# A change to a kernel

A Trainium2 kernel in Tile. Each change is traced through the code before it is run; then its result is given, and at the end why.

## The inputs

From the reference program:

~~~python
kernel_name = 'mk_adj_preln_d2_adj_64_eb52b3'
_drawn_inputs = setup_inputs
def setup_inputs(seed: int = 0):
    np.random.seed(seed)
    _w = jnp.asarray
    def _rec_inputs():
        import jax
        import jax.numpy as jnp
        _gk = jax.random.key(seed)
        x = -0.006082 + 1.001 * jax.random.normal(jax.random.fold_in(_gk, 1), (128, 128, 64), jnp.float32)
        _a = jax.random.bernoulli(jax.random.fold_in(_gk, 2), 0.0625, (128, 128, 128))
        _a = jnp.logical_or(_a, jnp.swapaxes(_a, -1, -2))
        _a = jnp.logical_or(_a, jnp.eye(128, dtype=bool))
        _af = _a.astype(jnp.float32)
        _af = _af * jax.random.uniform(jax.random.fold_in(_gk, 3), (128, 128, 128), jnp.float32, 0.05, 4.42607)
        adj = _af
        return x, adj
    x, adj = _rec_inputs()
    def _L0_gnn_setup():
        import jax, jax.numpy as jnp
        import numpy as np
        key = jax.random.key(seed)
        ks = jax.random.split(key, 6)
        B, N, F, H, O = (2, 512, 64, 192, 64)
        x = jax.random.normal(ks[0], (B, N, F), dtype=jnp.float32)
        adj = jax.random.normal(ks[1], (B, N, N), dtype=jnp.float32)
        W1 = jax.random.normal(ks[2], (2 * F, H), dtype=jnp.float32) * (1.0 / np.sqrt(2 * F))
        b1 = jax.random.normal(ks[3], (H,), dtype=jnp.float32) * 0.02
        W2 = jax.random.normal(ks[4], (H, O), dtype=jnp.float32) * (1.0 / np.sqrt(H))
        b2 = jax.random.normal(ks[5], (O,), dtype=jnp.float32) * 0.02
        return {'x': x, 'adj': adj, 'W1': W1, 'b1': b1, 'W2': W2, 'b2': b2}
    _L0_gnn_all = _L0_gnn_setup()
    _L0_gnn_in = {k: v for k, v in _L0_gnn_all.items() if k in ('W1', 'b1', 'W2', 'b2', )}
    del _L0_gnn_all
    def _L1_gnn_setup():
        import jax, jax.numpy as jnp
        import numpy as np
        B, N, F_IN, F_OUT = (32, 2048, 64, 64)
        key = jax.random.key(seed)
        k1, k2, k3 = jax.random.split(key, 3)
        vertices = jax.random.normal(k1, (B, N, F_IN), dtype=jnp.float32)
        g_mat = jax.random.uniform(k2, (B, N, N), dtype=jnp.float32)
        W = jax.random.normal(k3, (F_OUT, F_IN), dtype=jnp.float32) * (1.0 / np.sqrt(F_IN))
        return {'vertices': vertices, 'g_mat': g_mat, 'W': W}
    _L1_gnn_all = _L1_gnn_setup()
    _L1_gnn_in = {k: v for k, v in _L1_gnn_all.items() if k in ('W', )}
    del _L1_gnn_all
    return {
        "x": x,
        "adj": adj,
        "L0_gnn_W1": _L0_gnn_in["W1"],
        "L0_gnn_b1": _L0_gnn_in["b1"],
        "L0_gnn_W2": _L0_gnn_in["W2"],
        "L0_gnn_b2": _L0_gnn_in["b2"],
        "L1_gnn_W": _L1_gnn_in["W"],
    }
def setup_inputs(seed=0):
    import zlib
    import numpy as np
    out = dict(_drawn_inputs(seed))
    spreads = {}
    factors = {}
    for name, (base, spread) in spreads.items():
        noise = np.random.default_rng([zlib.crc32(name.encode()), seed]).standard_normal(out[name].shape)
        drawn = base * np.exp(spread * noise) if base else spread * noise
        out[name] = jnp.asarray(drawn.astype(out[name].dtype))
    for name, factor in factors.items():
        out[name] = (out[name] * factor).astype(out[name].dtype)
    return out
~~~

## The kernel

This version passes the check below. Parts that the changes do not touch are left out, as marked.

~~~python
from contextlib import ExitStack
import concourse.bass as bass
import concourse.tile as tile
from concourse import mybir
from concourse.masks import make_identity
# ... lines 6 to 11 stand in the diff
AX = mybir.AxisListType
PSUM = bass.MemoryType.PSUM
BIG = 128.0
def dense_path(tc, x, adj, W1, b1, W2, b2, W, out):
    nc = tc.nc
    B, N, F = x.shape
    H = W1.shape[1]
    O = W2.shape[1]
    P = 128
    HC = H // 2
    NJ = 4
    EPS = 1e-5
    with ExitStack() as ctx:
        const = ctx.enter_context(tc.tile_pool(name="dconst", bufs=1))
        work = ctx.enter_context(tc.tile_pool(name="dwork", bufs=2))
        ps = ctx.enter_context(tc.tile_pool(name="dps", bufs=2, space=PSUM))
        ident = const.tile([P, P], F32, tag="dident", name="dident")
        make_identity(nc, ident)
        eps = const.tile([P, 1], F32, tag="deps", name="deps")
        nc.gpsimd.memset(eps, EPS)
        wa = const.tile([F, H], F32, tag="dwa", name="dwa")
        wb = const.tile([F, H], F32, tag="dwb", name="dwb")
        w2 = const.tile([HC, 2, O], F32, tag="dw2", name="dw2")
        b1c = const.tile([HC, 2], F32, tag="db1", name="db1")
        b2s = const.tile([P, O], F32, tag="db2", name="db2")
        wl = const.tile([O, F], F32, tag="dwl", name="dwl")
        wlt = const.tile([F, O], F32, tag="dwlt", name="dwlt")
        nc.sync.dma_start(wa, W1[0:F, :])
        nc.sync.dma_start(wb, W1[F : 2 * F, :])
        nc.sync.dma_start(w2, W2.rearrange("(c h) o -> h c o", h=HC))
        nc.sync.dma_start(b1c, b1.rearrange("(c h) -> h c", h=HC))
        nc.sync.dma_start(b2s, b2.unsqueeze(0).to_broadcast([P, O]))
        nc.sync.dma_start(wl, W)
        pw = ps.tile([F, O], F32, tag="dsm", name="dpw")
        nc.tensor.transpose(pw, wl, ident[0:O, 0:O])
        nc.vector.tensor_copy(wlt, pw)
        def norm(src, tag):
            sm = work.tile([P, 1], F32, tag="dsmm", name=f"dsm{tag}")
            nc.vector.tensor_reduce(sm, src, AX.X, ALU.add)
# ... lines 51 to 65 left out
        with tc.For_i(0, B, 1) as b:
# ... lines 67 to 84 left out
            for c in range(2):
# ... lines 86 to 97 left out
                hm.append(work.tile([HC, N], F32, tag=f"dhm{c}", name=f"dhm{c}"))
            for jb in range(N // NJ):
# ... lines 100 to 109 left out
                js = slice(jb * NJ, (jb + 1) * NJ)
# ... lines 111 to 140 left out
def kernel_body(
# ... lines 142 to 145 left out
    W1: bass.AP,
    b1: bass.AP,
# ... lines 148 to 151 left out
):
    nc = tc.nc
    def mm(*args, **kw):
        return tc.keep_in_program_order(nc.tensor.matmul(*args, **kw))
    def tp(*args, **kw):
        return tc.keep_in_program_order(nc.tensor.transpose(*args, **kw))
    class Engine:
        held = True
        def __init__(self, engine):
            self.engine = engine
        def __getattr__(self, name):
            f = getattr(self.engine, name)
            def call(*args, **kw):
                ins = f(*args, **kw)
                return tc.keep_in_program_order(ins) if Engine.held else ins
            return call
    vec, act, pool, sp = (Engine(e) for e in (nc.vector, nc.scalar, nc.gpsimd, nc.sync))
    B, N, F = x.shape
    H = W1.shape[1]
    O = W2.shape[1]
    P = 128
    G = 4
    NG = B // G
    D = 6
    E = 128
    Q = 4
    QN = N // Q
    JH = 64
# ... lines 180 to 186 stand in the diff
    ovf = flag.tile([P, G], F32, tag="ovf", name="ovf")
    vec.memset(ovf, 0.0)
    ovi = flag.tile([1, 1], I32, tag="ovi", name="ovi")
    with ExitStack() as main:
        const = main.enter_context(tc.tile_pool(name="const", bufs=1))
        loads = main.enter_context(tc.tile_pool(name="loads", bufs=2))
        grp = main.enter_context(tc.tile_pool(name="grp", bufs=2))
        one = main.enter_context(tc.tile_pool(name="one", bufs=1))
        tmp = main.enter_context(tc.tile_pool(name="tmp", bufs=2))
        ps_g = main.enter_context(tc.tile_pool(name="ps_g", bufs=3, space=PSUM))
        ps_m = main.enter_context(tc.tile_pool(name="ps_m", bufs=2, space=PSUM))
        def gtile(name):
            return ps_g.tile([P, 2, 512], F32, tag="g", name=name)
        def mtile(name):
            return ps_m.tile([P, 512], F32, tag="m", name=name)
        eps = const.tile([P, 1], F32, tag="eps", name="eps")
        pool.memset(eps, EPS)
        first = const.tile([P, 1], F32, tag="first", name="first")
        act.activation(first, eps, AF.Sqrt)
        w2bd = const.tile([P, 2, O], F32, tag="w2bd", name="w2bd")
        vec.memset(w2bd, 0.0)
        wl1 = const.tile([P, P], F32, tag="wl1", name="wl1")
        vec.memset(wl1, 0.0)
        ident = const.tile([P, P], F32, tag="ident", name="ident")
        make_identity(nc, ident)
        id64 = const.tile([P, 4], F32, tag="id64", name="id64")
        vec.tensor_tensor(id64, ident[:, 0:4], ident[:, F : F + 4], ALU.add)
        ones = const.tile([P, P], F32, tag="ones", name="ones")
        pool.memset(ones, 1.0)
        oneb = const.tile([P, P], BF16, tag="oneb", name="oneb")
        vec.memset(oneb, 1.0)
        upper = const.tile([P, P], F32, tag="upper", name="upper")
        pool.affine_select(
            upper, ones, pattern=[[1, P]], base=0, channel_multiplier=-1,
            compare_op=ALU.is_gt, fill=0.0,
# ... lines 222 to 258 stand in the diff
        w2a = const.tile([C0, O], F32, tag="w2a", name="w2a")
        w2h = const.tile([C0, O], F32, tag="w2h", name="w2h")
        wl1t = const.tile([P, P], F32, tag="wl1t", name="wl1t")
        b2s = const.tile([P, O], F32, tag="b2s", name="b2s")
        b1c = const.tile([P, 1], F32, tag="b1c", name="b1c")
        bias = const.tile([P, H + O], F32, tag="bias", name="bias")
# ... lines 265 to 278 stand in the diff
                sp.dma_start(w2bd[s, p, :], W2[C0:H, :])
                sp.dma_start(wl1[s, s], W)
        b1x = tmp.tile([P, P], F32, tag="qj", name="b1x", bufs=1)
        wT = one.tile([P, P], F32, tag="wT", name="wT")
        def weights_a():
            vec.tensor_scalar(w2h, w2a, 0.5, None, ALU.mult)
            vec.tensor_copy(b1x, b1c.to_broadcast([P, P]))
        def weights_b():
            pb = mtile("pb")
# ... lines 288 to 294 stand in the diff
            pc = mtile("pc")
            mm(pc[:, 0:O], wT, w2h, start=True, stop=True)
            return pc
        def weights_c(pc):
            left = bias
            for i in range(3):
                pt = one.tile([P, H + O], BF16, tag=f"bp{i}", name=f"bp{i}")
                vec.tensor_copy(pt, left)
                if i == 0:
                    vec.tensor_scalar(biasp, pt, id64[:, i : i + 1], None, ALU.mult)
                    vec.tensor_copy(wp[:, 2 * H : 2 * H + O], pc[:, 0:O])
                else:
                    vec.scalar_tensor_tensor(
                        biasp, pt, id64[:, i : i + 1], biasp, ALU.mult, ALU.add
                    )
                if i < 2:
                    nxt = one.tile([P, H + O], F32, tag=f"br{i}", name=f"br{i}")
                    vec.tensor_tensor(nxt, left, pt, ALU.subtract)
                    left = nxt
        def weights_d():
            pl = mtile("pl")
# ... lines 316 to 321 stand in the diff
            return t.unsqueeze(axis).to_broadcast(shape)
        def norm_a(src, u):
            st = tmp.tile([P, G, 6], F32, tag="st", name=f"st{u}")
            mv = tmp.tile([P, G, 2], F32, tag="mv", name=f"mv{u}")
            for b in range(G):
                vec.bn_stats(st[:, b, :], src[:, b, :])
            for b in range(G):
                vec.bn_aggr(mv[:, b, :], st[:, b, :])
            return mv
        def norm_b(src, mv, to, u):
            sd = tmp.tile([P, G], F32, tag="sd", name=f"sd{u}")
            sq = act.activation(sd, mv[:, :, 1], AF.Sqrt, bias=eps)
            if u == "a1":
                tc.keep_in_program_order(sq)
            rs = tmp.tile([P, G], F32, tag="rs", name=f"rs{u}")
            vec.reciprocal(rs, sd)
            mr = tmp.tile([P, G], F32, tag="mr", name=f"mr{u}")
            vec.scalar_tensor_tensor(mr, mv[:, :, 0], -1.0, rs, ALU.mult, ALU.mult)
            for b in range(G):
                act.activation(
                    to(b), src[:, b, :], AF.Relu, bias=mr[:, b : b + 1], scale=rs[:, b : b + 1]
                )
        def load(g):
            d = groups[g] = {}
            d["x"] = loads.tile([P, G, F], F32, tag="x", name=f"x{g}", bufs=3)
            sp.dma_start(d["x"], x[g * G : (g + 1) * G].rearrange("b n f -> n b f"))
            d["adj"] = loads.tile([P, G, N], F32, tag="adj", name=f"adj{g}")
            sp.dma_start(d["adj"], adj[g * G : (g + 1) * G].rearrange("b j k -> j b k"))
        def pre_adj(g):
            d = groups[g]
            pt = mtile(f"pt{g}")
            for b in range(G):
                tp(pt[:, b * N : (b + 1) * N], d["adj"][:, b, :], ident)
            d["adjT"] = grp.tile([P, G, N], F32, tag="adjT", name=f"adjT{g}", bufs=3)
# ... lines 356 to 362 stand in the diff
        def pre_norm(g):
            d = groups[g]
            d["h"] = tmp.tile([P, 2, 2, F], F32, tag="h", name=f"h{g}", bufs=1)
            norm_b(d["x"], d["mv"], lambda b: d["h"][:, b % 2, b // 2, :], f"a{g}")
        def pre_rank(g):
            d = groups[g]
            pq = mtile(f"pq{g}")
            mm(
                pq, triq, d["maskT"].rearrange("k b j -> k (b j)"), start=True, stop=True
            )
            d["qs"] = grp.tile([P, G, N], BF16, tag="qs", name=f"qs{g}")
            qf = d["qs"].rearrange("k b j -> k (b j)")
            act.activation(qf, pq, AF.Copy)
            d["ov"] = grp.tile([P, G, N], BF16, tag="ov", name=f"ov{g}")
            vec.tensor_scalar(d["ov"], d["qs"], float(D) + BIG, None, ALU.is_ge)
# ... lines 378 to 417 stand in the diff
            for r in range(2):
                tp(
                    ph[:, r * N : (r + 1) * N],
                    d["h"][:, r].rearrange("n p f -> n (p f)"),
                    ident,
                )
            d["hT"] = tmp.tile([P, 2, N], F32, tag="hT", name=f"hT{g}", bufs=1)
            act.activation(
                d["hT"].rearrange("p r n -> p (r n)"), ph[:, 0 : 2 * N], AF.Copy
            )
        def pre_count(g):
            d = groups[g]
# ... lines 430 to 445 stand in the diff
                d["half"], pd[:, G : 2 * G], -0.5, 0.5, ALU.mult, ALU.add
            )
            d["nb"] = tmp.tile([P, G], BF16, tag="nb", name=f"nb{g}")
            vec.tensor_copy(d["nb"], pd[:, G : 2 * G])
# ... lines 450 to 456 stand in the diff
            for p in range(2):
                s = slice(p * F, (p + 1) * F)
                mm(
                    pp[:, p, 0 : 2 * H + O], d["hT"][s, r], wp[s, :],
                    start=True, stop=False, skip_group_check=True,
                )
            for p in range(2):
                s = slice(p * F, (p + 1) * F)
                mm(
                    pp[:, p, H : 2 * H + O], oneb[s, :], biasp[s, :],
# ... lines 467 to 521 stand in the diff
            mm(pv[:, 0:G], upb, d["nb"], start=True, stop=True)
            mm(pv[:, G : 2 * G], oneb, d["nb"], start=True, stop=True)
            vec.tensor_tensor(ovf, ovf, pv[:, G : 2 * G], ALU.max)
            mid = tmp.tile([P, G], F32, tag="mid", name=f"mid{g}")
            vec.tensor_tensor(mid, d["half"], pv[:, 0:G], ALU.subtract)
            d["et"] = tmp.tile([P, G, E], F32, tag="et", name=f"et{g}", bufs=1)
            for b in range(G):
                act.activation(d["et"][:, b, :], iov, AF.Abs, bias=mid[:, b : b + 1])
        def pre_place(g):
            d = groups[g]
            pj = mtile(f"pj{g}")
            for b in range(G):
                mm(
                    pj[:, b * N : (b + 1) * N], d["ov"][:, b, :], trib,
                    start=b == 0, stop=False, skip_group_check=True,
                )
            mm(
# ... lines 539 to 545 stand in the diff
            for b in range(G):
# ... lines 547 to 560 stand in the diff
        def pre_edge_d(g):
            d = groups[g]
            pg = mtile(f"pgq{g}")
            for b in range(G):
                mm(
# ... lines 566 to 572 stand in the diff
        def edge_x(g, r):
            d = groups[g]
            if r == 0:
                d["X"] = grp.tile([P, G, H], F32, tag="X", name=f"X{g}", bufs=1)
            px = mtile(f"px{g}_{r}")
# ... lines 578 to 591 stand in the diff
            for p in range(2):
                bs = slice(2 * p, 2 * p + 2)
                pool.tensor_tensor(
                    d["hs"][:, bs], d["hm0"][:, 0, bs], d["hm0"][:, 1, bs], ALU.add
                )
        def edge_sum(g):
            d = groups[g]
            ph = mtile(f"pe0{g}")
            for b in range(G):
# ... lines 601 to 610 stand in the diff
                d["u0"], ph.rearrange("h (b j) -> h b j", b=G), d["hs"], ALU.add
            )
        def edge_sum1(g):
            d = groups[g]
            ph = mtile(f"pe1{g}")
            for i, (l, m) in enumerate((("X", "RT"), ("z", None))):
                for b in (0, 2, 1, 3):
                    p, r = b // 2, b % 2
                    mm(
                        ph[p * C1 : (p + 1) * C1, r * N : (r + 1) * N], d[l][:, b, C0:H],
                        d[m][:, b, :] if m else mident, start=i + r == 0, stop=i == 1,
                        skip_group_check=True,
                    )
            d["u1"] = tmp.tile([P, 2, N], F32, tag="u1", name=f"u1{g}", bufs=1)
            vec.tensor_tensor(
                d["u1"], ph[:, 0 : 2 * N].rearrange("h (r j) -> h r j", r=2), d["hm1"], ALU.add
            )
        def post0(g):
            d = groups[g]
            py = mtile(f"py{g}")
            d["py"] = py
            for p in range(2):
                s = slice(p * O, (p + 1) * O)
                mm(
                    py[s, 0 : 2 * N], w2h,
                    d["u0"][:, 2 * p : 2 * p + 2].rearrange("h r j -> h (r j)"),
                    start=True, stop=False, skip_group_check=True,
                )
            w = w2bd.rearrange("h p o -> h (p o)")
            mm(
                py[:, 0 : 2 * N], w, d["u1"].rearrange("h r j -> h (r j)"),
                start=False, stop=True, skip_group_check=True,
            )
            d["ys"] = tmp.tile([P, 2, N], F32, tag="ys", name=f"ys{g}", bufs=1)
            act.activation(
                d["ys"].rearrange("p r j -> p (r j)"), py[:, 0 : 2 * N], AF.Copy
            )
        def post1(g):
            d = groups[g]
            pt = mtile(f"pty{g}")
            for r in range(2):
                tp(pt[:, r * N : (r + 1) * N], d["ys"][:, r], ident)
            d["x1"] = grp.tile([P, G, F], F32, tag="x1", name=f"x1{g}")
            vec.tensor_tensor(
# ... lines 655 to 657 left out
                ALU.add,
            )
            d["mv"] = norm_a(d["x1"], f"b{g}")
        def post2(g):
            d = groups[g]
            d["h2"] = tmp.tile([P, G, F], F32, tag="h2", name=f"h2{g}", bufs=1)
            norm_b(d["x1"], d["mv"], lambda b: d["h2"][:, b, :], f"b{g}")
        def post3(g):
            d = groups[g]
            pg = mtile(f"pga{g}")
            for b in (0, 2, 1, 3):
                p, r = b // 2, b % 2
                mm(
                    pg[p * F : (p + 1) * F, r * N : (r + 1) * N], d["h2"][:, b], d["adjT"][:, b],
                    start=True, stop=True,
                )
            d["agg"] = tmp.tile([P, 2, N], F32, tag="agg", name=f"agg{g}", bufs=1)
            act.activation(
                d["agg"].rearrange("p r n -> p (r n)"), pg[:, 0 : 2 * N], AF.Copy
            )
        def post4(g):
            d = groups.pop(g)
            po = mtile(f"po{g}")
            por = po[:, 0 : G * O].rearrange("j (p r o) -> j r p o", p=2, r=2)
            for r in range(2):
                mm(por[:, r], d["agg"][:, r], wl1t, start=True, stop=True)
            ot = tmp.tile([P, G, O], F32, tag="ot", name=f"ot{g}", bufs=1)
            vec.tensor_tensor(
# ... lines 686 to 805 stand in the diff
        weights_a()
        pre_adj(0)
        pre_norm(0)
        pc = weights_b()
# ... lines 810 to 852 stand in the diff
        for t in range(T):
            pieces(BEHIND, t, NG - 1)
        om = one.tile([P, 1], F32, tag="om", name="om")
        vec.tensor_reduce(om, ovf, AX.X, ALU.max)
        vec.tensor_scalar(ovi, om[0:1, :], float(E), None, ALU.is_gt)
    over = nc.values_load(ovi[0:1, 0:1], min_val=0, max_val=1)
    with tc.If(over > 0):
        dense_path(tc, x, adj, W1, b1, W2, b2, W, out)
_INS = ["x", "adj", "L0_gnn_W1", "L0_gnn_b1", "L0_gnn_W2", "L0_gnn_b2", "L1_gnn_W"]
_OUTS = [((128, 128, 64), "float32")]
def kernel(**inputs):
# ... lines 864 to 869 left out
    arrays, args = {}, []
    for name in _INS:
        a = _np.ascontiguousarray(inputs[name])
        arrays[f"in_{name}_dram"] = a
        args.append(nc.dram_tensor(f"in_{name}_dram", a.shape, _mybir.dt.from_np(a.dtype), kind="ExternalInput").ap())
    for i, (shape, dtype) in enumerate(_OUTS):
        dt = _mybir.dt.from_np(_np.dtype(dtype))
        args.append(nc.dram_tensor(f"out_{i}_dram", shape, dt, kind="ExternalOutput").ap())
    with _tile.TileContext(nc) as tc:
        kernel_body(tc, *args)
    r = _run(nc, [arrays], core_ids=[0])
    got = tuple(r.results[0][f"out_{i}_dram"] for i in range(len(_OUTS)))
    return got[0]
~~~

## The check

Each version is built for the chip and then run in the instruction-level simulator with its race detector on. The run must end, and the outputs must be finite and agree with the reference within bounds. A version can fail by a data race, a semaphore race, a deadlock, NaN or inf, wrong values, a read of memory that it has not written, or a refusal by the build. The simulator fills memory that was never written with NaN and refuses most reads of bytes that still belong to an earlier tile. Tile gives a tile its slot at its first write; tiles of one tag take their slots in the order in which the code first writes them, while other ready work may be reordered; a deadlock over slots is found when the kernel is built.

## Change 1, to the kernel above

~~~diff
--- before.py
+++ after.py
@@ -6,6 +6,7 @@
 from concourse._compat import with_exitstack
 F32 = mybir.dt.float32
 BF16 = mybir.dt.bfloat16
+F32R = mybir.dt.float32r
 I32 = mybir.dt.int32
 AF = mybir.ActivationFunctionType
 ALU = mybir.AluOpType
@@ -180,7 +181,8 @@
     ND = D * JH
     C0 = 128
     C1 = H - C0
-    K3 = 3 * QN
+    CA = 2 * H + C1
+    CW = CA + 2 * H
     EPS = 1e-5
     assert N == P and F == 64 and O == F and C1 == 64 and B == NG * G
     flag = ctx.enter_context(tc.tile_pool(name="flag", bufs=1))
@@ -222,37 +224,31 @@
         )
         trib = const.tile([P, P], BF16, tag="trib", name="trib")
         vec.scalar_tensor_tensor(trib, ident, BIG, upper, ALU.mult, ALU.add)
-        triq = const.tile([P, P], BF16, tag="triq", name="triq")
-        vec.memset(triq, 0.0)
+        triq = const.tile([P, P], F32R, tag="triq", name="triq")
+        vec.memset(triq.bitcast(F32), 0.0)
         for q in range(Q):
             s = slice(q * QN, (q + 1) * QN)
             vec.tensor_copy(triq[s, s], trib[s, s])
-        triq3 = tmp.tile([P, Q, 3, QN], BF16, tag="u0", name="triq3", bufs=1)
-        for part in range(3):
-            vec.tensor_copy(
-                triq3[:, :, part], triq.rearrange("p (q j) -> p q j", q=Q)
-            )
         iov = const.tile([P, E], F32, tag="iov", name="iov")
         pool.iota(
             iov, pattern=[[1, E]], base=0, channel_multiplier=0,
             allow_small_or_imprecise_dtypes=True,
         )
-        rks = const.tile([P, D, G * N], BF16, tag="rks", name="rks")
-        for i in range(D):
-            pool.memset(rks[:, i], float(i) + BIG)
         mident = const.tile([P, P], F32, tag="mident", name="mident")
-        identb = const.tile([P, P], BF16, tag="identb", name="identb")
+        identr = const.tile([P, P], F32R, tag="identr", name="identr")
+        oner = const.tile([P, 2], F32R, tag="oner", name="oner")
         id32 = const.tile([P, QN], F32, tag="id32", name="id32")
-        id3 = const.tile([P, QN], BF16, tag="id3", name="id3")
+        id32r = const.tile([P, QN], F32R, tag="id32r", name="id32r")
         upb = const.tile([P, P], BF16, tag="upb", name="upb")
         ioe = const.tile([P, E], F32, tag="ioe", name="ioe")
         def constants():
             vec.tensor_scalar(mident, ident, -1.0, None, ALU.mult)
-            vec.tensor_copy(identb, ident)
+            vec.tensor_copy(identr, ident)
             vec.tensor_reduce(
                 id32, ident.rearrange("p (q j) -> p j q", q=Q), AX.X, ALU.add
             )
-            vec.tensor_copy(id3, id32)
+            vec.tensor_copy(id32r, id32)
+            vec.tensor_copy(oner, ones[:, 0:2])
             vec.tensor_copy(upb, upper)
             vec.tensor_scalar(ioe, iov, BIG, None, ALU.add)
         w1 = const.tile([P, 2, H], F32, tag="w1", name="w1")
@@ -265,14 +261,26 @@
         wp = const.tile([P, 2 * H + O], F32, tag="wp", name="wp")
         wab = wp[:, H : 2 * H]
         biasp = const.tile([P, H + O], BF16, tag="biasp", name="biasp")
+        K0 = (slice(0, C0), slice(C1, H))
+        K1 = (slice(C0, H), slice(0, C1))
+        def halves(p):
+            return ((K0[p], slice(0, C0)), (K1[p], slice(C0, H)))
         def weight_loads():
             act.dma_start(w2a, W2[0:C0, :])
             act.dma_start(b1c, b1[0:C0].unsqueeze(1))
-            act.dma_start(bias[:, 0:H], b1.unsqueeze(0).to_broadcast([P, H]))
+            for p in range(2):
+                for to, us in halves(p):
+                    act.dma_start(
+                        bias[p * F : (p + 1) * F, to],
+                        b1[us].unsqueeze(0).to_broadcast([F, us.stop - us.start]),
+                    )
             act.dma_start(b2s, b2.unsqueeze(0).to_broadcast([P, O]))
             for p in range(2):
                 s = slice(p * F, (p + 1) * F)
-                sp.dma_start(w1[s], W1.rearrange("(t f) h -> f t h", t=2))
+                for to, us in halves(p):
+                    sp.dma_start(
+                        w1[s, :, to], W1[:, us].rearrange("(t f) h -> f t h", t=2)
+                    )
         def weight_loads2():
             for p in range(2):
                 s = slice(p * F, (p + 1) * F)
@@ -288,7 +296,9 @@
             mm(pb[:, 0:O], b1x, w2h, start=True, stop=True)
             vec.tensor_tensor(wab, w1[:, 0], w1[:, 1], ALU.add)
             pw = mtile("pw")
-            tp(pw[:, 0:P], wab[:, 0:C0], ident)
+            for p in range(2):
+                s = slice(p * F, (p + 1) * F)
+                tp(pw[:, s], wab[s, K0[p]], ident[s, s])
             vec.tensor_tensor(bias[:, H : H + O], pb[:, 0:O], b2s, ALU.add)
             vec.tensor_scalar(wp[:, 0:H], w1[:, 1], -1.0, None, ALU.mult)
             vec.tensor_copy(wT, pw[:, 0:P])
@@ -316,6 +326,19 @@
             tp(pl[:, 0:P], wl1, ident)
             vec.tensor_copy(wl1t, pl[:, 0:P])
         groups: dict[int, dict] = {}
+        cas = []
+        for i in range(2):
+            t = const.tile([P, 2, 2, CW], F32R, tag=f"ca{i}", name=f"ca{i}")
+            pool.memset(t[:, :, :, H : H + C1].bitcast(F32), 0.0)
+            cas.append(t)
+        def ca_of(g, part, t, b, us=None):
+            p, r = b // 2, b % 2
+            a = CA + p * H if t else p * (H + C1)
+            us = us[p] if us else slice(0, H)
+            return cas[g % 2][:, part, r, a + us.start : a + us.stop]
+        def window(g, part, r, a):
+            return cas[g % 2][:, part, r, a : a + P]
+        LOWER, UPPER, BOTH = C0, H, CA + C0
         def bc(t, n, axis):
             shape = list(t.shape)
             shape.insert(axis, n)
@@ -356,7 +379,7 @@
             act.activation(
                 d["adjT"].rearrange("k b j -> k (b j)"), pt, AF.Copy
             )
-            d["maskT"] = grp.tile([P, G, N], BF16, tag="maskT", name=f"maskT{g}")
+            d["maskT"] = grp.tile([P, G, N], F32R, tag="maskT", name=f"maskT{g}")
             vec.tensor_scalar(d["maskT"], d["adjT"], 0.0, None, ALU.is_gt)
             if "mv" not in d:
                 d["mv"] = norm_a(d["x"], f"a{g}")
@@ -378,40 +401,12 @@
         def pre_slots(g, first, last):
             d = groups[g]
             if first == 0:
-                d["S"] = one.tile([P, D, G * N], BF16, tag="S", name=f"S{g}")
-            n = last - first
-            vec.tensor_tensor(
-                d["S"][:, first:last], bc(d["qs"].rearrange("k b j -> k (b j)"), n, 1),
-                rks[:, first:last], ALU.is_equal,
-            )
-            if last < D:
-                return
-            d["S3"] = grp.tile([K3, Q, D, G * N], BF16, tag="S3", name=f"S3{g}")
-            for q in range(Q):
-                for part in range(3):
-                    sp.dma_start(
-                        d["S3"][part * QN : (part + 1) * QN, q],
-                        d["S"][q * QN : (q + 1) * QN],
-                    )
-        def first_ranks(g, qp):
-            d = groups[g]
-            pk = gtile(f"pk{g}_{qp}")
-            if qp == 0:
-                d["q3"] = tmp.tile([K3, Q, G * N], BF16, tag="T", name=f"q3{g}", bufs=3)
-            for i in range(2):
-                q = 2 * qp + i
-                mm(
-                    pk[0:K3, i], triq3[:, q].rearrange("k t j -> k (t j)"),
-                    d["maskT"].rearrange("k b j -> k (b j)"), start=True, stop=True,
-                )
-            act.activation(d["q3"][:, 2 * qp : 2 * qp + 2], pk[0:K3], AF.Copy)
-        def first_slots(g, q):
-            d = groups[g]
-            if "S3" not in d:
-                d["S3"] = grp.tile([K3, Q, D, G * N], BF16, tag="S3", name=f"S3{g}")
-            vec.tensor_tensor(
-                d["S3"][:, q], bc(d["q3"][:, q], D, 1), rks[0:K3], ALU.is_equal
-            )
+                d["S"] = grp.tile([P, D, G * N], F32R, tag="S", name=f"S{g}")
+            for i in range(first, last):
+                vec.tensor_scalar(
+                    d["S"][:, i], d["qs"].rearrange("k b j -> k (b j)"), float(i) + BIG, None,
+                    ALU.is_equal,
+                )
         def pre_hT(g):
             d = groups[g]
             ph = mtile(f"ph{g}")
@@ -430,16 +425,20 @@
             pd = mtile(f"pd{g}")
             for b in range(G):
                 mm(
-                    pd[:, b : b + 1], d["maskT"][:, b, :], oneb[:, 0:1], start=True, stop=True
-                )
+                    pd[:, 2 * (G + b) : 2 * (G + b) + 2], d["maskT"][:, b, :], oner,
+                    start=True, stop=True,
+                )
+            for b in range(G):
                 mm(
                     pd[:, G + b : G + b + 1], d["ov"][:, b, :], oneb[:, 0:1], start=True, stop=True
                 )
-            d["dn"] = grp.tile([P, 2, G], F32, tag="dn", name=f"dn{g}")
-            vec.tensor_copy(d["dn"].rearrange("j t b -> j (t b)"), pd[:, 0 : 2 * G])
+            d["dn"] = grp.tile([P, G], F32, tag="dn", name=f"dn{g}")
+            vec.tensor_copy(
+                d["dn"], pd[:, 2 * G : 4 * G].rearrange("j (b t) -> j b t", t=2)[:, :, 0]
+            )
             d["ns"] = grp.tile([P, G], F32, tag="ns", name=f"ns{g}")
             vec.scalar_tensor_tensor(
-                d["ns"], pd[:, G : 2 * G], float(Q * D), d["dn"][:, 0], ALU.add, ALU.subtract
+                d["ns"], pd[:, G : 2 * G], float(Q * D), d["dn"], ALU.add, ALU.subtract
             )
             d["half"] = tmp.tile([P, G], F32, tag="half", name=f"half{g}")
             vec.tensor_scalar(
@@ -450,7 +449,6 @@
         def pre_proj(g, r):
             d = groups[g]
             if r == 0:
-                d["ca"] = grp.tile([P, 3, 2, G, H], BF16, tag="ca", name=f"ca{g}")
                 d["z"] = grp.tile([P, G, H], F32, tag="z", name=f"z{g}")
                 d["e"] = grp.tile([P, G, O], F32, tag="e", name=f"e{g}", bufs=3)
             pp = gtile(f"pp{g}_{r}")
@@ -467,55 +465,32 @@
                     start=False, stop=True, skip_group_check=True,
                 )
             x = pp[:, :, 0 : 2 * H].rearrange("n p (t u) -> n p t u", t=2)
-            parts = [
-                d["ca"][:, i].rearrange("n t (p r) u -> n r p t u", p=2)[:, r] for i in range(3)
-            ]
-            act.activation(parts[0], x, AF.Copy)
-            rest = tmp.tile([P, 2, 2, H], F32, tag="rest", name=f"rest{g}_{r}")
+            def part(i, t):
+                c = cas[g % 2][:, i, r]
+                c = c[:, CA:CW] if t else c[:, 0 : 2 * (H + C1)]
+                return c.rearrange("n (p u) -> n p u", p=2)[:, :, 0:H]
+            for t in range(2):
+                act.activation(part(0, t), x[:, :, t], AF.Copy)
             def zs():
                 for p in range(2):
                     b = 2 * p + r
-                    for us, f in ((slice(0, C0), AF.Abs), (slice(C0, H), AF.Relu)):
+                    for (of, us), f in zip(halves(p), (AF.Abs, AF.Relu)):
                         act.activation(
-                            d["z"][:, b, us], x[:, p, 1, us], f, scale=d["ns"][:, b : b + 1]
+                            d["z"][:, b, us], x[:, p, 1, of], f, scale=d["ns"][:, b : b + 1]
                         )
             def es():
                 for p in range(2):
                     b = 2 * p + r
                     act.activation(
                         d["e"][:, b], pp[:, p, 2 * H : 2 * H + O], AF.Copy,
-                        scale=d["dn"][:, 0, b : b + 1],
-                    )
-            def second():
-                act.activation(parts[1], rest, AF.Copy)
-            def third(engine):
-                for t in range(2):
-                    engine.tensor_tensor(
-                        parts[2][:, :, t], rest[:, :, t], parts[1][:, :, t], ALU.subtract
-                    )
-            def add_x():
-                pool.tensor_tensor(d["e"], d["e"], d["x"], ALU.add)
-            if g == 0:
-                vec.tensor_tensor(rest, x, parts[0], ALU.subtract)
-                return zs, es, second, third, add_x
+                        scale=d["dn"][:, b : b + 1],
+                    )
             zs()
             es()
-            vec.tensor_tensor(rest, x, parts[0], ALU.subtract)
-            second()
-            third(pool)
+            for t in range(2):
+                vec.tensor_tensor(part(1, t), x[:, :, t], part(0, t), ALU.subtract)
             if r == 1:
-                add_x()
-        def pre_stack(g):
-            d = groups[g]
-            d["k3"] = grp.tile([K3, Q, 2, G, H], BF16, tag="k3", name=f"k3{g}")
-            order = [(part, q) for part in range(3) for q in range(Q)]
-            if g == 0:
-                order = [(part, q) for qp in range(2) for part in range(3) for q in (2 * qp, 2 * qp + 1)]
-            for part, q in order:
-                sp.dma_start(
-                    d["k3"][part * QN : (part + 1) * QN, q],
-                    d["ca"][q * QN : (q + 1) * QN, part],
-                )
+                pool.tensor_tensor(d["e"], d["e"], d["x"], ALU.add)
         def pre_edge_a(g):
             d = groups[g]
             pv = mtile(f"pv{g}")
@@ -539,7 +514,7 @@
                 pj.rearrange("j (b k) -> j b k", b=G), upb, bc(d["nb"], N, 2),
                 start=False, stop=True, skip_group_check=True,
             )
-            d["qj"] = tmp.tile([P, G, N], BF16, tag="qj", name=f"qj{g}", bufs=1)
+            d["qj"] = tmp.tile([P, G, N], F32R, tag="qj", name=f"qj{g}", bufs=1)
             act.activation(d["qj"].rearrange("j b k -> j (b k)"), pj, AF.Copy)
         def pre_edge_b(g):
             d = groups[g]
@@ -547,14 +522,14 @@
                 act.activation(
                     d["et"][:, b, :], d["et"][:, b, :], AF.Relu, bias=d["half"][:, b : b + 1]
                 )
-            d["R"] = grp.tile([P, G, E], BF16, tag="R", name=f"R{g}")
+            d["R"] = grp.tile([P, G, E], F32R, tag="R", name=f"R{g}")
             act.activation(d["R"], d["et"], AF.Relu, bias=ones[:, 0:1], scale=-1.0)
         def pre_edge_c(g):
             d = groups[g]
             pr = mtile(f"prt{g}")
             for b in range(G):
                 mm(
-                    pr[:, b * N : (b + 1) * N], d["R"][:, b, :], identb, start=True, stop=True
+                    pr[:, b * N : (b + 1) * N], d["R"][:, b, :], identr, start=True, stop=True
                 )
             d["RT"] = grp.tile([P, G, N], F32, tag="RT", name=f"RT{g}")
             act.activation(d["RT"].rearrange("e b j -> e (b j)"), pr, AF.Copy)
@@ -566,7 +541,7 @@
                     pg[:, b * E : (b + 1) * E], d["qj"][:, b, :], d["R"][:, b, :],
                     start=True, stop=True,
                 )
-            d["S2"] = grp.tile([P, G, E], BF16, tag="S2", name=f"S2{g}")
+            d["S2"] = grp.tile([P, G, E], F32R, tag="S2", name=f"S2{g}")
             vec.tensor_tensor(
                 d["S2"], pg.rearrange("k (b e) -> k b e", b=G), bc(ioe, G, 1), ALU.is_equal
             )
@@ -578,14 +553,15 @@
             for p in range(2):
                 b = 2 * p + r
                 for t, one_hot in enumerate(("S2", "R")):
-                    for i in range(3):
+                    for i in range(2):
                         mm(
-                            px[:, p * H : (p + 1) * H], d[one_hot][:, b, :], d["ca"][:, i, t, b],
-                            start=t + i == 0, stop=t + i == 3,
+                            px[:, p * H : (p + 1) * H], d[one_hot][:, b, :], ca_of(g, i, t, b),
+                            start=t + i == 0, stop=t + i == 2,
                         )
-            pxv = px[:, 0 : 2 * H].rearrange("e (p u) -> e p u", p=2)
-            act.activation(d["X"][:, r::2, 0:C0], pxv[:, :, 0:C0], AF.Abs)
-            act.activation(d["X"][:, r::2, C0:H], pxv[:, :, C0:H], AF.Relu)
+            wide = px.rearrange("e (p u) -> e p u", p=2)[:, :, 0:C0]
+            act.activation(d["X"][:, r::2, 0:C0], wide, AF.Abs)
+            slim = px[:, C0 : C0 + 2 * C1].rearrange("e (p u) -> e p u", p=2)
+            act.activation(d["X"][:, r::2, C0:H], slim, AF.Relu)
         def slot_sum(g):
             d = groups[g]
             d["hs"] = tmp.tile([P, G, N], F32, tag="hs", name=f"hs{g}", bufs=1)
@@ -601,10 +577,10 @@
                 o = ph[:, b * N : (b + 1) * N]
                 mm(o, d["X"][:, b, 0:C0], d["RT"][:, b, :], start=True, stop=False)
                 mm(o, d["z"][:, b, 0:C0], mident, start=False, stop=False)
-                for i in range(3):
+                for i in range(2):
                     mm(
-                        o, d["ca"][:, i, 0, b, 0:C0], d["maskT"][:, b, :],
-                        start=False, stop=i == 2,
+                        o, ca_of(g, i, 0, b, K0), d["maskT"][:, b, :],
+                        start=False, stop=i == 1,
                     )
             d["u0"] = tmp.tile([P, G, N], F32, tag="u0", name=f"u0{g}", bufs=1)
             vec.tensor_tensor(
@@ -686,120 +662,117 @@
                 ot, po[:, 0 : G * O].rearrange("j (b o) -> j b o", b=G), d["x1"], ALU.add
             )
             sp.dma_start(out[g * G : (g + 1) * G].rearrange("b n o -> n b o"), ot)
+        ROWS = [slice(q * QN, (q + 1) * QN) for q in range(Q)]
+        THERE, BACK = tuple(range(Q)), tuple(reversed(range(Q)))
         class Job:
-            def __init__(self, g, kind, b, jh, qp):
-                self.g, self.kind, self.b, self.jh, self.qp = g, kind, b, jh, qp
-                self.gt = gtile(f"g{g}_{kind}_{b}_{jh}_{qp}")
-                if kind == 0:
-                    self.parts = [(b, slice(0, C0), slice(0, P))]
+            def __init__(self, g, kind, b, s):
+                self.g, self.kind, self.b, self.s = g, kind, b, s
+                self.gt = [gtile(f"g{g}_{kind}_{b}_{s}_{i}") for i in range(2)]
+            def bank(self, jh, i):
+                n = (jh + self.s) % 2
+                return self.gt[n][:, i, 0:ND].rearrange("h (d j) -> h d j", d=D)
+            def nodes(self, q, n, part):
+                g, b, jh = self.g, self.b, (self.s + q) % 2
+                if self.kind == 0:
+                    c = ca_of(g, part, 0, b, K0)
                 else:
-                    self.parts = [
-                        (2 * p + b, slice(C0, H), slice(p * C1, (p + 1) * C1)) for p in range(2)
-                    ]
-            def cols(self, rows, i):
-                return self.gt[rows, i, 0:ND].rearrange("h (d j) -> h d j", d=D)
+                    c = window(g, part, b, (LOWER, UPPER)[n])
+                j0 = (b + 2 * n) * N + jh * JH
+                mm(
+                    self.bank(jh, q // 2), c[ROWS[q]], groups[g]["S"][ROWS[q], :, j0 : j0 + JH],
+                    start=n + part == 0, stop=False, skip_group_check=True,
+                )
+            def centres(self, w, n, part):
+                g, b, v = self.g, self.b, w % 2
+                if self.kind == 0:
+                    a = ca_of(g, part, 1, b, K0)
+                else:
+                    a = window(g, part, b, BOTH)
+                mm(
+                    self.bank(w // 2, (v + n) % 2)[:, :, v * QN : (v + 1) * QN],
+                    a[ROWS[w]], bc(id32r[ROWS[w]], D, 1),
+                    start=False, stop=n + part == 2, skip_group_check=True,
+                )
             def fill(self):
-                d = groups[self.g]
-                j0 = self.jh * JH
-                for i in range(2):
-                    q = 2 * self.qp + i
-                    for b, us, rows in self.parts:
-                        mm(
-                            self.cols(rows, i), d["k3"][:, q, 0, b, us],
-                            d["S3"][:, q, :, b * N + j0 : b * N + j0 + JH],
-                            start=True, stop=False, skip_group_check=True,
-                        )
-                for w in range(2):
-                    for i in range(2):
-                        for b, us, rows in self.parts:
-                            mm(
-                                self.cols(rows, i)[:, :, w * QN : (w + 1) * QN],
-                                d["k3"][:, 2 * self.jh + w, 1, b, us], bc(id3[0:K3, :], D, 1),
-                                start=False, stop=w == 1, skip_group_check=True,
-                            )
+                rounds = [(self.nodes, n) for n in range(1 + self.kind)]
+                rounds += [(self.centres, n) for n in range(2)]
+                order = THERE
+                for f, n in rounds:
+                    for part in range(2):
+                        for q in order:
+                            f(q, n, part)
+                        order = BACK if order is THERE else THERE
             def drain(self):
-                g, b, jh, qp = self.g, self.b, self.jh, self.qp
+                g, b = self.g, self.b
                 d = groups[g]
-                js = slice(jh * JH, (jh + 1) * JH)
+                halves_of_j = [(n + self.s) % 2 for n in range(2)]
                 if self.kind == 0:
                     if "hm0" not in d:
                         d["hm0"] = grp.tile([P, 2, G, N], F32, tag="hm0", name=f"hm0{g}")
-                    vec.tensor_reduce(
-                        d["hm0"][:, qp, b, js],
-                        self.gt[:, :, 0:ND].rearrange("h i (d j) -> h j i d", d=D),
-                        AX.XY, ALU.add, apply_absolute_value=True,
-                    )
+                    for n, jh in enumerate(halves_of_j):
+                        vec.tensor_reduce(
+                            d["hm0"][:, n, b, jh * JH : (jh + 1) * JH],
+                            self.gt[n][:, :, 0:ND].rearrange("h i (d j) -> h j i d", d=D),
+                            AX.XY, ALU.add, apply_absolute_value=True,
+                        )
                     return
-                key = f"T{b}_{jh}"
-                if key not in d:
-                    d[key] = tmp.tile([P, 2, 2 * D, JH], F32, tag="T", name=f"{key}_{g}", bufs=3)
-                    d[key + "n"] = 0
-                act.activation(
-                    d[key][:, qp].rearrange("h (i d) j -> h i d j", i=2),
-                    self.gt[:, :, 0:ND].rearrange("h i (d j) -> h i d j", d=D),
-                    AF.Relu,
-                )
-                d[key + "n"] += 1
-                t = d[key]
-                for n in (D, D // 2):
-                    pool.tensor_tensor(t[:, qp, 0:n], t[:, qp, 0:n], t[:, qp, n : 2 * n], ALU.add)
-                if d[key + "n"] == 2:
-                    if "hm1" not in d:
-                        d["hm1"] = grp.tile([P, 2, N], F32, tag="hm1", name=f"hm1{g}")
-                    n = D // 2
-                    pool.tensor_tensor(t[:, 0, 0:n], t[:, 0, 0:n], t[:, 1, 0:n], ALU.add)
-                    pool.tensor_tensor(t[:, 0, 0], t[:, 0, 0], t[:, 0, 1], ALU.add)
-                    pool.tensor_tensor(d["hm1"][:, b, js], t[:, 0, 0], t[:, 0, 2], ALU.add)
+                t = tmp.tile([P, 2, 2 * D, JH], F32, tag="T", name=f"T{g}_{b}_{self.s}", bufs=4)
+                for n, jh in enumerate(halves_of_j):
+                    act.activation(
+                        t[:, jh].rearrange("h (i d) j -> h i d j", i=2),
+                        self.gt[n][:, :, 0:ND].rearrange("h i (d j) -> h i d j", d=D),
+                        AF.Relu,
+                    )
+                n = D // 2
+                for m in (D, n):
+                    pool.tensor_tensor(t[:, :, 0:m], t[:, :, 0:m], t[:, :, m : 2 * m], ALU.add)
+                o = d.pop(f"T{b}", None)
+                if o is None:
+                    d[f"T{b}"] = t
+                    return
+                if "hm1" not in d:
+                    d["hm1"] = grp.tile([P, 2, N], F32, tag="hm1", name=f"hm1{g}")
+                pool.tensor_tensor(t[:, :, 0:n], t[:, :, 0:n], o[:, :, 0:n], ALU.add)
+                pool.tensor_tensor(t[:, :, 0], t[:, :, 0], t[:, :, 1], ALU.add)
+                pool.tensor_tensor(
+                    d["hm1"][:, b].rearrange("h (n j) -> h n j", n=2), t[:, :, 0], t[:, :, 2],
+                    ALU.add,
+                )
         AHEAD = {
             0: (pre_adj,),
-            2: (pre_norm, pre_hT,),
-            3: (pre_rank, lambda g: pre_slots(g, 0, 2),),
-            4: (lambda g: pre_slots(g, 2, 4),),
-            5: (pre_count,),
-            6: (lambda g: pre_slots(g, 4, D),),
-            7: (lambda g: pre_proj(g, 0),),
-            9: (pre_edge_a,),
-            12: (lambda g: pre_proj(g, 1), pre_stack,),
-            19: (pre_edge_b,),
-            20: (pre_place,),
-            21: (pre_edge_c,),
-            23: (pre_edge_d,),
+            1: (pre_norm, pre_hT, pre_rank),
+            2: (lambda g: pre_slots(g, 0, 3), pre_count),
+            3: (lambda g: pre_slots(g, 3, D), lambda g: pre_proj(g, 0),),
+            4: (pre_edge_a,),
+            6: (lambda g: pre_proj(g, 1),),
+            9: (pre_edge_b, pre_place),
+            10: (pre_edge_c,),
+            11: (pre_edge_d,),
         }
         OWN = {
-            14: (lambda g: edge_x(g, 0),),
-            15: (lambda g: edge_x(g, 1),),
+            7: (lambda g: edge_x(g, 0),),
+            8: (lambda g: edge_x(g, 1),),
         }
         BEHIND = {
             0: (slot_sum,),
             1: (edge_sum,),
-            4: (edge_sum1,),
-            8: (post0,),
-            10: (post1,),
-            15: (post2,),
-            16: (post3,),
-            19: (post4,),
+            2: (edge_sum1,),
+            4: (post0,),
+            5: (post1,),
+            7: (post2,),
+            8: (post3,),
+            10: (post4,),
         }
         ORDER = []
         for r in range(2):
-            for jh in range(2):
-                ORDER += [(0, b, jh, qp) for b in (r, 2 + r) for qp in range(2)]
-                ORDER += [(1, r, jh, qp) for qp in range(2)]
+            for s in range(2):
+                ORDER += [(0, 2 * s + r, 0), (0, 2 * s + r, 1), (1, r, s)]
         T = len(ORDER)
         def pieces(table, t, g):
             if 0 <= g < NG:
                 for f in table.get(t, ()):
                     if (f, g) not in early:
                         f(g)
-        ORDER0 = []
-        for jh in range(2):
-            for qp in range(2):
-                ORDER0 += [(0, b, jh, qp) for b in range(G)] + [(1, r, jh, qp) for r in range(2)]
-        c0s = [a for a in ORDER if a[0] == 0]
-        c1s = [a for a in ORDER if a[0] == 1]
-        ORDERL = []
-        for i in range(4):
-            ORDERL += c0s[3 * i : 3 * i + 3] + c1s[2 * i : 2 * i + 2]
-        ORDERL += c0s[12:]
         load(0)
         weight_loads()
         groups[0]["mv"] = norm_a(groups[0]["x"], "a0")
@@ -810,43 +783,30 @@
         load(1)
         weight_loads2()
         pre_hT(0)
-        first_ranks(0, 0)
         weights_c(pc)
         constants()
         pre_rank(0)
         pre_count(0)
-        steps = [pre_proj(0, 0), pre_proj(0, 1)]
-        for (zs, es, second, third, add_x), engine in zip(steps, (pool, vec)):
-            if engine is vec:
-                first_slots(0, 0)
-            second()
-            third(engine)
-        pre_stack(0)
-        first_ranks(0, 1)
-        first_slots(0, 1)
-        for zs, es, second, third, add_x in steps:
-            zs()
-            es()
-        add_x()
-        first_slots(0, 2)
+        pre_proj(0, 0)
+        pre_slots(0, 0, D)
+        pre_proj(0, 1)
         pre_adj(1)
         pre_norm(1)
-        first_slots(0, 3)
         Engine.held = False
         early = {(f, 1) for f in (pre_adj, pre_norm)}
         FIRST = {
-            2: pre_edge_a, 4: pre_place, 6: lambda g: weights_d(), 7: pre_edge_b, 9: pre_edge_d, 10: pre_edge_c
+            1: (pre_edge_a,), 2: (pre_place,), 3: (lambda g: weights_d(), pre_edge_b),
+            4: (pre_edge_c,), 5: (pre_edge_d,),
         }
         for g in range(NG):
             if 0 < g < NG - 1:
                 load(g + 1)
-            order = ORDER0 if g == 0 else ORDERL if g == NG - 1 else ORDER
-            for t, args in enumerate(order):
+            for t, args in enumerate(ORDER):
                 job = Job(g, *args)
                 job.fill()
                 job.drain()
-                if g == 0 and t in FIRST:
-                    FIRST[t](0)
+                if g == 0:
+                    pieces(FIRST, t, g)
                 pieces(OWN, t, g)
                 pieces(BEHIND, t, g - 1)
                 pieces(AHEAD, t, g + 1)
~~~

### Trace

1. The diff, hunk by hunk.
- `F32R` is added. `K3` goes; `CA = 448`, `CW = 832`.
- `triq`, `maskT`, `S`, `qj`, `R`, `S2` become F32R. `triq3`, `rks`, `identb`, `id3` go; `identr`, `oner`, `id32r` come.
- `K0`, `K1`, `halves`: `bias` and `w1` are loaded with columns permuted for p=1.
- `weights_b`: one transpose becomes two, on row halves, into `pw`.
- `cas`: two persistent F32R tiles [128,2,2,832], with a zero gap.
- `pre_slots`: `tensor_scalar` into `S`; the `S3` and `k3` DMAs go.
- `pre_count`: new columns of `pd`; `dn` shrinks.
- `pre_proj`: two parts, written into `cas`.
- `edge_x`, `edge_sum`: two parts; new views of `px`.
- `Job`: two `gtile`s, 32-row matmuls, new drain, tag `T` with 4 buffers.
- Schedule tables: 12 steps.

2. Weight layout. For p=0, `halves` gives (0:128→0:128), (128:192→128:192), the identity. For p=1, storage 64:192 takes hidden 0:128 and storage 0:64 takes hidden 128:192. All 192 columns of `w1` and `bias` are written on both partition halves, before `weights_b` and `weights_c`. `zs` reads `x[:, p, 1, of]` and writes `z[..., us]`, which restores the natural order.

3. Layout of `cas`. `part(i, 0)` views 0:512 as two blocks of 256 and writes 0:192 and 256:448. The gap 192:256 is the memset `H : H + C1`. `part(i, 1)` writes 448:640 and 640:832. `LOWER` = 128:256 is [p0 hidden 128:192, zeros]. `UPPER` = 192:320 is [zeros, p1 hidden 128:192]. `BOTH` = 576:704 is [p0 storage 128:192, p1 storage 0:64]. Every byte read has a writer. `constants()` precedes `pre_rank(0)` and `pre_count(0)`, so `oner`, `identr`, `id32r` are ready.

4. `pd`. Degrees go to columns 8:16 in pairs, overflow counts to 4:8, each a single start/stop group. `dn` takes columns 8, 10, 12, 14. Columns 0:4 are unwritten and no printed line reads them.

5. `edge_x`. Are the views of `px` right? p=0 fills 0:192, p=1 fills 192:384. `wide` splits 512 into 2×256 and reads 0:128 and 256:384; the second is p1 storage 64:192, hidden 0:128. `slim` reads 128:192 and 192:256, both hidden 128:192. `stop=t + i == 2` falls on the last matmul, t=1, i=1. Each p group finishes before the next `start`.

6. `Job.fill`, written-bits. `bank(jh, i)` with `jh = (s+q) % 2` gives n = (2s+q) % 2 = q % 2 and i = q // 2. So q=0→gt0 bank 0, q=1→gt1 bank 0, q=2→gt0 bank 1, q=3→gt1 bank 1. Each bank gets one `start` (n=0, part=0) over 128 partitions and all 384 columns; all later matmuls add. For centres, n=0: w=0→jh 0, i 0; w=1→jh 0, i 1; w=2→jh 1, i 0; w=3→jh 1, i 1. For n=1 the i flips. Each bank thus receives both 32-column halves, from the node rows of its `jh`. `bank` maps `jh` through `s` on both sides, and the drain's `(n + s) % 2` inverts it. The sums are complete.

7. `Job.fill`, row tiles against banks. The Trainium skill, "PSUM — Partial Sum Buffer", states that writes from different row tiles into one bank × quadrant collide, and that software must synchronise them. With s=0, name the banks A=gt0.0, B=gt1.0, C=gt0.1, D=gt1.1. The sequence of (row tile, bank) for kind 0:
- nodes part 0: 0A 1B 2C 3D; part 1: 3D 2C 1B 0A.
- centres n=0 part 0: 0A 1C 2B 3D; part 1: 3D 2B 1C 0A.
- centres n=1 part 0: 0C 1A 2D 3B; part 1 reversed.

Bank B is written by tile 1 at position 7 and by tile 2 at position 11. Between them stand 0A, 0A, 1C. Position 10 uses tile 1's rows again, so it follows position 7 on the array. Bank C: tile 2 at 6, tile 1 at 10, with only tiles 1, 0, 0 between; here the two consecutive tile-0 matmuls (8, 9) are the separator. The Trainium skill, "TensorE: Matmul & The Clock Gate", states that matmuls start and end in program order. So 6 ends before 8 ends, 9 shares rows with 8, and 10 starts after 9. The turn 0A, 0C, 1A closes likewise: 1A follows 0C, which shares rows with 0A. The `THERE`/`BACK` alternation supplies this separator at every change of round. Whether the race detector credits such a chain is not stated by the skill.

8. The split transpose. `tp(pw[:, 0:64], wab[0:64, 0:128], ident[0:64, 0:64])` is directly followed by `tp(pw[:, 64:128], wab[64:128, 64:192], ident[64:128, 64:128])`. Operands start at partitions 0 and 64, so these are two different row tiles. Both write `pw`, one `mtile` [128, 512] fp32, a single bank, on all 128 partitions. Does anything separate them? They are neighbours on TensorE. The second reads `wab` and `ident`, already awaited by the first. `tc.keep_in_program_order` gives order in the queue, and Tile gives two TensorE instructions queue order only. No same-row matmul stands between, unlike step 7. The cited PSUM page says disjoint columns do not avoid a collision. The old code had one full-array transpose here. `pre_proj` puts its two row halves into `pp[:, 0]` and `pp[:, 1]`, different banks. This pair is an unguarded bank conflict, met in the prologue.

9. Slots. Tag `g` has 3 slots and each job takes two. Job 1 holds slots 0 and 1; job 2 takes slot 2 at q=0 and waits at q=1 for job 1's drain, which depends only on earlier matmuls. Tag `T`: at most two tiles of a pair are live, with 4 buffers. `cas[(g+1) % 2]` is rewritten at step 3, after `edge_sum(g-1)` at step 1 has read it. `hm0` and `hm1` are complete after 12 jobs.

10. Operands and space. F32R matmuls pair F32R with F32R, and `oner` has two columns. `pre_place` and the overflow count stay bf16. Engine writes of F32R go to SBUF; the Trainium skill does not say more on their legality, so a refusal stays open. Space added per partition: `cas` 26 KiB, `S` 24 KiB, `T` 24 KiB against 18. Space removed: `S3` 48 KiB, `k3` 24 KiB, `ca` 18 KiB. The total falls.

11. Weighing. Indexing, written-bits and slots close. The first fault in program order is step 8, the two row-tile transposes into one bank of `pw`. It depends on the detector modelling row tiles for transposes. Behind it come the job banks of step 7, should the chain not be credited, then a refusal over F32R, then rounding in the two-part split. The forecast is a PSUM bank conflict.

Verdict before the run: it fails with a data race (chance of passing: 40 in 100).

### Result

The version failed with a data race.

~~~text
PsumBankConflict: PSUM bank conflict (core 0): PE WRITE(pw_185) and the earlier PE WRITE(pw_185) both use PSUM bank 6, partitions 0-31, and nothing orders them: the earlier instruction is PE instruction #6 and engine PE is only synchronized with PE instructions through #4. PSUM collision: two Tensor Engine matmuls from different row tiles (stationary operands at SBUF partitions 0 and 64, tiling mode 64x128) write the same PSUM bank quadrant (partitions 0-127 and 0-127) without ordering. The PE array runs different row tiles of one tiling mode concurrently; on trn2 this is NRT error 1004 (PSUM_COLLISION) at 4 or more fp32 columns per matmul and silently wrong sums at 1-2 columns.
Prior Instruction I-186 :  PE Matmult wait:S[DVE_49]>=25 out=[dt.float32@pw_185_set:[[512, 128], [1, 64]]] in=[dt.float32@ident_90_set:[[128, 64], [1, 64]], dt.float32@wp_127_set+192:[[448, 64], [1, 128]]] start_tensor_calc=True stop_tensor_calc=True is_transpose=True tile_size=(64, 128) tile_position=(0, 0) 
Current Instruction I-187 :  PE Matmult out=[dt.float32@pw_185_set+64:[[512, 128], [1, 64]]] in=[dt.float32@ident_90_set+8256:[[128, 64], [1, 64]], dt.float32@wp_127_set+28928:[[448, 64], [1, 128]]] start_tensor_calc=True stop_tensor_calc=True is_transpose=True tile_size=(64, 128) tile_position=(64, 0)  update:S[PE_49]+=2
~~~

## Trying a fix

Step 8 found this fault: I-186 and I-187 are its two `tp` calls, tile positions (0, 0) and (64, 0), both writing `pw_185` in bank 6. Each row tile needs its own bank, as `pp` has; a `gtile` supplies two without undoing the permuted weight layout.

~~~diff
--- before.py
+++ after.py
@@ -296,11 +296,11 @@
             mm(pb[:, 0:O], b1x, w2h, start=True, stop=True)
             vec.tensor_tensor(wab, w1[:, 0], w1[:, 1], ALU.add)
-            pw = mtile("pw")
+            pw = gtile("pw")
             for p in range(2):
                 s = slice(p * F, (p + 1) * F)
-                tp(pw[:, s], wab[s, K0[p]], ident[s, s])
+                tp(pw[:, p, 0:F], wab[s, K0[p]], ident[s, s])
             vec.tensor_tensor(bias[:, H : H + O], pb[:, 0:O], b2s, ALU.add)
             vec.tensor_scalar(wp[:, 0:H], w1[:, 1], -1.0, None, ALU.mult)
-            vec.tensor_copy(wT, pw[:, 0:P])
+            vec.tensor_copy(wT.rearrange("u (p f) -> u p f", p=2), pw[:, :, 0:F])
             pc = mtile("pc")
             mm(pc[:, 0:O], wT, w2h, start=True, stop=True)
~~~

The transposes now write banks `pw[:, 0]` and `pw[:, 1]`, and the copy gathers the same 128 columns into `wT`. Tag `g` has three slots and none is held this early, so PSUM stays at eight banks and no deadlock arises. What remains is what this fault hid: the detector may refuse the 32-row matmuls of `Job.fill`, or the two-part rounding may miss the bounds. Chance of passing: 70 in 100.

The patched version failed with a data race.

~~~text
PsumBankConflict: PSUM bank conflict (core 0): PE WRITE(g0_0_0_0_0_320) and the earlier PE WRITE(g0_0_0_0_0_320) both use PSUM bank 1, partitions 0-31, and nothing orders them: the earlier instruction is PE instruction #45 and engine PE is only synchronized with PE instructions through #29. PSUM collision: two Tensor Engine matmuls from different row tiles (stationary operands at SBUF partitions 64 and 32, tiling mode 32x128) write the same PSUM bank quadrant (partitions 0-127 and 0-127) without ordering. The PE array runs different row tiles of one tiling mode concurrently; on trn2 this is NRT error 1004 (PSUM_COLLISION) at 4 or more fp32 columns per matmul and silently wrong sums at 1-2 columns. Order the two with a semaphore wait, or put them on different banks. (neuron-cc's scheduler fences such pairs, in a pass concourse does not run; Tile serializes the accesses to each PSUM bank.)
[cut]
~~~

### A second try, on top of the first

The first fault is gone; one that it hid shows, in a message whose end is cut. Tile `g0_0_0_0_0` is `gt[0]` of job (0, 0, 0), and its second bank is step 7's bank C. `nodes` part 1 writes C with rows 64-95 (PE #45); `centres` with w=1, n=0, part 0 writes it with rows 32-63 four matmuls later. The pair of tile-0 matmuls between is not credited. The added 32-row `centres` sets this off: `nodes` alone keeps quarter q in one bank, `gt[q % 2][:, q // 2]`, whereas `centres` rotates row tiles over the banks, in both kinds. A repair must add each centre without a second row tile in a bank. A contraction over all 128 rows with a 64-column slice of `identr` adds the same values and leaves `nodes` packed.

~~~diff
--- before.py
+++ after.py
@@ -683,6 +683,6 @@
                     start=n + part == 0, stop=False, skip_group_check=True,
                 )
-            def centres(self, w, n, part):
-                g, b, v = self.g, self.b, w % 2
+            def centres(self, q, n, part):
+                g, b, jh = self.g, self.b, (self.s + q) % 2
                 if self.kind == 0:
                     a = ca_of(g, part, 1, b, K0)
@@ -690,11 +690,11 @@
                     a = window(g, part, b, BOTH)
                 mm(
-                    self.bank(w // 2, (v + n) % 2)[:, :, v * QN : (v + 1) * QN],
-                    a[ROWS[w]], bc(id32r[ROWS[w]], D, 1),
-                    start=False, stop=n + part == 2, skip_group_check=True,
+                    self.bank(jh, q // 2),
+                    a, bc(identr[:, jh * JH : (jh + 1) * JH], D, 1),
+                    start=False, stop=part == 1, skip_group_check=True,
                 )
             def fill(self):
                 rounds = [(self.nodes, n) for n in range(1 + self.kind)]
-                rounds += [(self.centres, n) for n in range(2)]
+                rounds += [(self.centres, 0)]
                 order = THERE
                 for f, n in rounds:
~~~

Each bank now sees one 32-row tile and then full-array matmuls, which share rows with every tile and run in another tiling mode. Centres fall from 16 matmuls per job to 8, each over 384 columns; row k of `identr` selects centre j = k, so the sums stay. The main risk is a detector that wants a wait between the two tiling modes as well. The rounding of two parts may still miss the bounds. No tile is added. Chance of passing: 72 in 100.

The patched version passed the check.

The run confirms both patches in the simulator; the patched version was not run on a chip. Together they cure the two conflicts: `pw` has a bank per row tile, and each job bank takes one 32-row tile before the full-array `centres`. Separate banks were not the only repair, as the words "needs" and "must" in the two tries suggest: the second message also offers a semaphore wait between the two writes. The second patch gives up the change's 32-row packing of `centres`, though `nodes` keeps it. `id32r` and its copy in `constants()` now have no printed reader and can go.

## Why change 1 failed

The rule is in the Trainium skill, "PSUM — Partial Sum Buffer": different row tiles must not write one bank × quadrant at the same time, and software has to keep them apart. `tc.keep_in_program_order` fixes only the order in the queue. In `weights_b` the earlier kernel was safe because `tp(pw[:, 0:P], wab[:, 0:C0], ident)` was a single full-array instruction.

The same rule decides the second fault, in `Job.fill`. A run of matmuls between two row tiles, even with a repeated row tile in it, did not count as order between their writes. The earlier `fill` contracted over the `K3` = 96 rows of `k3`, always from partition 0, so no second row tile reached a bank.

A chip would likely be harmed by the split transposes: the message and the same page give error 1004 at 4 or more fp32 columns per matmul, and each transpose writes 64. For the job banks the check shows missing order; whether the start and end order that step 7 relied on would spare a chip was not tested.

The trace in hindsight. Step 8 decided the first run: it named both transposes, their row tiles and the single bank of `pw`. The doubt of step 11, whether row tiles are modelled for transposes, is settled: they are.

Step 7 closed on an inference, that a matmul on shared rows separates its neighbours. The first try's run reached the job banks and refused it, at the very pair for bank C that the step had listed. Step 11 had ranked this fault next.

Step 10's refusal over F32R and step 11's fear of the two-part rounding did not occur: the patched version was built and agreed with the reference within bounds.

To carry over. When a change splits a matmul or PE transpose by the start partition of its SBUF operands, the pieces become different row tiles; check that pieces from different row tiles of one tiling mode write different PSUM banks or quadrants, or that a semaphore wait or an explicit drain orders them. Queue order does not do so, disjoint columns do not help, and the 32-row matmuls that stood between two such writes here did not pass for order.
